# A change to a kernel

A Trainium2 kernel in Tile for eight cores. Each change is traced through the code before it is run; then its result is given, and at the end why.

## The inputs

From the reference program:

~~~python
kernel_name = 'mk_cond_seq_d2_seqx_r4_0ddc69'
~~~

The reference program's inputs, by name, type and shape, before any split over the cores:

~~~text
x: bfloat16 [4, 512, 256]
cond_1024: bfloat16 [4, 256]
L0_cond_ln1_w: bfloat16 [256]
L0_cond_ln1_b: bfloat16 [256]
L0_cond_ln2_w: bfloat16 [256]
L0_cond_ln2_b: bfloat16 [256]
L0_cond_wq: bfloat16 [256, 256]
L0_cond_bq: bfloat16 [256]
L0_cond_wk: bfloat16 [256, 256]
L0_cond_bk: bfloat16 [256]
L0_cond_wv: bfloat16 [256, 256]
L0_cond_bv: bfloat16 [256]
L0_cond_wo: bfloat16 [256, 256]
L0_cond_bo: bfloat16 [256]
L0_cond_wt_attn: bfloat16 [256, 512]
L0_cond_bt_attn: bfloat16 [512]
L0_cond_wt_ffn: bfloat16 [256, 512]
L0_cond_bt_ffn: bfloat16 [512]
L0_cond_w1: bfloat16 [256, 1024]
L0_cond_b1: bfloat16 [1024]
L0_cond_w2: bfloat16 [1024, 256]
L0_cond_b2: bfloat16 [256]
L1_cond_Wm: bfloat16 [256, 1536]
L1_cond_bm: bfloat16 [1536]
L1_cond_Lam_re: bfloat16 [64]
L1_cond_Lam_im: bfloat16 [64]
L1_cond_B_re: bfloat16 [64, 256]
L1_cond_B_im: bfloat16 [64, 256]
L1_cond_C_re: bfloat16 [256, 64]
L1_cond_C_im: bfloat16 [256, 64]
L1_cond_D_diag: bfloat16 [256]
L1_cond_log_step: bfloat16 [64]
L1_cond_Wc: bfloat16 [256, 512]
L1_cond_bc: bfloat16 [512]
L1_cond_W1: bfloat16 [256, 1024]
L1_cond_b1: bfloat16 [1024]
L1_cond_W2: bfloat16 [1024, 256]
L1_cond_b2: bfloat16 [256]
~~~

## The kernel

This version passes the check below.

~~~python
import contextlib
import ml_dtypes
import numpy as np
from concourse import bass, mybir
F32 = mybir.dt.float32
BF = mybir.dt.bfloat16
I32 = mybir.dt.int32
AF = mybir.ActivationFunctionType
ALU = mybir.AluOpType
AX = mybir.AxisListType
ENG = mybir.EngineType
EPS = 1e-5
MAGIC = 12582912.0
TWO_PI = float(2 * np.pi * (1 - 1e-6))
def input_shard_spec():
    return {
        "x": (("core_a", "core_b"), None, None),
        "cond_1024": (("core_a", "core_b"), None),
    }
def _consts():
    c = np.zeros((128, 450), np.float32)
    c[:, 0:128] = np.eye(128)
    for p in range(128):
        c[p, 128 + (p + 64) % 128] = 1.0
    c[0, 256:384] = 1.0
    for h in range(2):
        c[:, 384 + 32 * h:400 + 32 * h] = np.arange(1, 17)
        c[:, 400 + 32 * h:416 + 32 * h] = 16 * np.arange(16) + 256 * h
    c[0:64, 448] = 1.0
    c[64:, 448] = -1.0
    c[:, 449] = 1.0
    return c.astype(ml_dtypes.bfloat16)
def _selector():
    c = np.zeros((8, 2, 4, 128), np.float32)
    for r in range(8):
        c[r, r // 4, r % 4, :] = 1.0
    return c.reshape(8, 1024).astype(ml_dtypes.bfloat16)
def kernel(tc, ins, outs):
    nc = tc.nc
    out = outs[0]
    V, S, G, P = nc.vector, nc.scalar, nc.gpsimd, nc.tensor
    with contextlib.ExitStack() as es:
        sb = es.enter_context(tc.tile_pool(name="sb", bufs=1))
        wk2 = es.enter_context(tc.tile_pool(name="wk2", bufs=2))
        wk4 = es.enter_context(tc.tile_pool(name="wk4", bufs=4))
        PS = bass.MemoryType.PSUM
        psS = es.enter_context(tc.tile_pool(name="psS", bufs=4, space=PS))
        psT = es.enter_context(tc.tile_pool(name="psT", bufs=3, space=PS))
        psA = es.enter_context(tc.tile_pool(name="psA", bufs=1, space=PS))
        psM = psT
        wkp9 = es.enter_context(tc.tile_pool(name="wkp9", bufs=9))
        es.enter_context(tc.manual_schedule())
        def T(name, shape, dtype=F32):
            return sb.tile(shape, dtype, name=name)
        def wview(key):
            return ins[key][:, :].rearrange("(t p) n -> p t n", p=128)
        def rview(key, lo=0, n=None):
            r = ins[key][:] if n is None else ins[key][lo:lo + n]
            return r.rearrange("(o n) -> o n", o=1)
        def chunks(key, lo=0, n=None):
            r = ins[key][:] if n is None else ins[key][lo:lo + n]
            return r.rearrange("(t p) -> t p", p=128)
        cst = T("cst", [128, 450], BF)
        ident = cst[:, 0:128]
        swp = cst[:, 128:256]
        e0 = cst[:, 256:384]
        sg = cst[:, 448:449]
        RC1 = T("RC1", [128, 128], BF)
        RC2 = T("RC2", [128, 128], BF)
        BP = T("BP", [128, 1280], BF)
        SEL = T("SEL", [128, 2, 512], BF)
        BC = T("BC", [128, 2, 128], BF)
        wqp = T("wqp", [128, 2, 16, 32], BF)
        wkp = T("wkp", [128, 2, 16, 32], BF)
        V.memset(RC1[:], 0.0)
        V.memset(RC1[32:36, :].rearrange("p (j d) -> p j d", d=32)[:, :, 16:17], 1.0)
        V.memset(RC2[:], 0.0)
        ones1 = T("ones1", [1, 1], BF)
        V.memset(ones1[:], 1.0)
        mhalf = T("mhalf", [128, 2])
        V.memset(mhalf[:], -0.5)
        ebase = T("ebase", [128, 1])
        V.memset(ebase[:], float(np.e))
        hsel = T("hsel", [128, 2])
        V.memset(hsel[:, 0:1], 0.0)
        V.memset(hsel[:, 1:2], 1.0)
        V.memset(wqp[:], 0.0)
        V.memset(wkp[:], 0.0)
        V.memset(BP[:], 0.0)
        V.memset(BC[:], 0.0)
        G.memset(SEL[:], 0.0)
        x_sb = T("x_sb", [128, 4, 256], BF)
        cond_r = T("cond_r", [1, 256], BF)
        R3 = T("R3", [3, 64], BF)
        lam = T("lam", [128, 3])
        wta = T("wta", [128, 2, 512], BF)
        wk_s = T("wk_s", [128, 2, 256], BF)
        wq_s = T("wq_s", [128, 2, 256], BF)
        wv_s = T("wv_s", [128, 2, 256], BF)
        wo_s = T("wo_s", [128, 2, 256], BF)
        wtf = T("wtf", [128, 2, 512], BF)
        Wm_s = T("Wm_s", [128, 2, 1536], BF)
        Wc_s = T("Wc_s", [128, 2, 512], BF)
        w1_s = T("w1_s", [128, 2, 1024], BF)
        w2_s = T("w2_s", [128, 8, 256], BF)
        W1_s = T("W1_s", [128, 2, 1024], BF)
        W2_s = T("W2_s", [128, 8, 256], BF)
        Bst = T("Bst", [128, 256], BF)
        Cst = T("Cst", [128, 2, 3, 64], BF)
        B2_r = T("B2_r", [1, 256], BF)
        cdram = nc.inline_tensor(_consts(), name="cst_tab")
        sdram = nc.inline_tensor(_selector(), name="sel_tab")
        D = nc.sync.dma_start
        Dg = G.dma_start
        def padded(t):
            return t.rearrange("p (j d) -> p j d", d=32)[:, :, 0:16]
        D(out=x_sb[:], in_=ins["x"][0].rearrange("(t p) d -> p t d", p=128))
        S.dma_start(out=cond_r[:], in_=ins["cond_1024"][:, :])
        D(out=cst[:], in_=cdram[:, :])
        S.dma_start(out=wta[:], in_=wview("L0_cond_wt_attn"))
        Dg(out=RC1[64:68, :], in_=chunks("L0_cond_bt_attn"))
        Dg(out=RC1[68:70, :], in_=chunks("L0_cond_ln1_w"))
        Dg(out=RC1[70:72, :], in_=chunks("L0_cond_ln1_b"))
        D(out=wk_s[:], in_=wview("L0_cond_wk"))
        S.dma_start(out=wq_s[:], in_=wview("L0_cond_wq"))
        D(out=padded(RC1[0:4, :]), in_=ins["L0_cond_bq"][:].rearrange("(g j d) -> g j d", g=4, j=4))
        S.dma_start(out=padded(RC1[32:36, :]), in_=ins["L0_cond_bk"][:].rearrange("(g j d) -> g j d", g=4, j=4))
        for i, key in enumerate(("L1_cond_log_step", "L1_cond_Lam_im", "L1_cond_Lam_re")):
            D(out=R3[i:i + 1, :], in_=rview(key))
        D(out=wv_s[:], in_=wview("L0_cond_wv"))
        D(out=wtf[:], in_=wview("L0_cond_wt_ffn"))
        D(out=Wm_s[:], in_=wview("L1_cond_Wm"))
        D(out=Wc_s[:], in_=wview("L1_cond_Wc"))
        Dg(out=BP[0:1, 0:256], in_=rview("L0_cond_bv"))
        Dg(out=RC2[0:4, :], in_=chunks("L0_cond_bt_ffn"))
        Dg(out=RC2[4:14, :], in_=chunks("L1_cond_bm", 0, 1280))
        Dg(out=RC2[14:18, :], in_=chunks("L1_cond_bc"))
        D(out=RC2[18:20, :], in_=chunks("L0_cond_ln2_w"))
        D(out=RC2[20:22, :], in_=chunks("L0_cond_ln2_b"))
        D(out=RC2[22:24, :], in_=chunks("L1_cond_D_diag"))
        D(out=BP[0:1, 768:1024], in_=rview("L1_cond_bm", 1280, 256))
        D(out=W2_s[:], in_=wview("L1_cond_W2"))
        D(out=B2_r[:], in_=rview("L1_cond_b2"))
        D(out=Bst[0:64, :], in_=ins["L1_cond_B_re"][:, :])
        D(out=Bst[64:128, :], in_=ins["L1_cond_B_im"][:, :])
        D(out=Cst[:, :, 0, :], in_=wview("L1_cond_C_re"))
        D(out=Cst[:, :, 1, :], in_=wview("L1_cond_C_im"))
        D(out=wo_s[:], in_=wview("L0_cond_wo"))
        D(out=BP[0:1, 256:512], in_=rview("L0_cond_bo"))
        D(out=w1_s[:], in_=wview("L0_cond_w1"))
        D(out=BC[0:8, 0, :], in_=chunks("L0_cond_b1"))
        D(out=SEL[0:8, :, :].rearrange("p a b -> p (a b)"), in_=sdram[:, :])
        D(out=w2_s[:], in_=wview("L0_cond_w2"))
        D(out=BP[0:1, 512:768], in_=rview("L0_cond_b2"))
        D(out=W1_s[:], in_=wview("L1_cond_W1"))
        D(out=BC[0:8, 1, :], in_=chunks("L1_cond_b1"))
        half_v = V.partition_id() & 1
        half_g = G.partition_id() & 1
        half_pe = P.partition_id() & 1
        slot = V.partition_id() & 6
        hm = T("hm", [128, 1])
        Ms = T("Ms", [128, 8, 128], BF)
        G.memset(Ms[:], 0.0)
        Vau = T("Vau", [128, 4, 16, 17], BF)
        G.memset(Vau[:, :, :, 16:17], 1.0)
        S.preload_act_table_set("trig_and_small")
        rv = T("rv", [128, 8, 2])
        evs = [T(f"ev{q}", [128, 8, 256], BF) for q in range(2)]
        yo = [T(f"yo{q}", [128, 256], BF) for q in range(2)]
        cc = es.enter_context(tc.collective(replica_groups=[list(range(8))], shared_outs=[rv[:], evs[0][:], evs[1][:]], sems=3))
        def gts(o, a, s1, op0, s2=None, op1=None, eng=None):
            eng = eng or G
            if op1 is None:
                eng.tensor_scalar(out=o, in0=a, scalar1=s1, scalar2=None, op0=op0)
            else:
                eng.tensor_scalar(out=o, in0=a, scalar1=s1, scalar2=s2, op0=op0, op1=op1)
        def gtt(o, a, b, op, eng=None):
            (eng or G).tensor_tensor(out=o, in0=a, in1=b, op=op)
        mv1 = T("mv1", [128, 4, 2])
        rs1 = T("rs1", [128, 4])
        ve1 = T("ve1", [128, 4])
        xh = T("xh", [128, 4, 256], BF)
        tps = psT.tile([128, 8], F32, name="tps", tag="T")
        for c in range(2):
            P.matmul(tps[:, c:c + 1], cond_r[0:1, c * 128:(c + 1) * 128], ones1[:], start=True, stop=True)
        tT = T("tT", [128, 2], BF)
        S.copy(tT[:], tps[:, 0:2])
        for b in range(2):
            for t in (2 * b, 2 * b + 1):
                st = wk4.tile([128, 6], F32, name="st")
                V.bn_stats(out=st[:], in_=x_sb[:, t, :])
                V.bn_aggr(out=mv1[:, t, :], in_=st[:])
            gts(ve1[:, 2 * b:2 * b + 2], mv1[:, 2 * b:2 * b + 2, 1], EPS, ALU.add, eng=V)
            gtt(rs1[:, 2 * b:2 * b + 2], ve1[:, 2 * b:2 * b + 2], mhalf[:, 0:2], ALU.pow)
        c1p = psT.tile([128, 8], F32, name="c1p", tag="T")
        for i in range(4):
            for k in range(2):
                P.matmul(c1p[:, i:i + 1], wta[:, k, i * 128:(i + 1) * 128], tT[:, k:k + 1], start=(k == 0), stop=(k == 1))
        r1p = psT.tile([128, 128], BF, name="r1p", tag="T")
        P.transpose(r1p[:], RC1[:], ident)
        r1 = T("r1", [128, 72])
        S.copy(r1[:], r1p[:, 0:72])
        lmp = psA.tile([128, 4], F32, name="lmp", tag="A")
        for o in (0, 64):
            P.matmul(lmp[o:o + 64, 0:3], R3[:], cst[0:3, 0:3], start=True, stop=True)
        S.copy(lam[:], lmp[:, 0:3])
        md1 = T("md1", [128, 4])
        m1 = T("m1", [128, 4])
        tmp1 = T("tmp1", [128, 2])
        bq4 = T("bq4", [128, 4])
        bkc = r1[:, 32:36]
        V.tensor_tensor(out=md1[:], in0=c1p[:, 0:4], in1=r1[:, 64:68], op=ALU.add)
        V.tensor_copy(out=wkp[:, :, :, 0:16], in_=wk_s[:].rearrange("p t (h d) -> p t h d", d=16))
        V.scalar_tensor_tensor(out=m1[:, 0:2], in0=md1[:, 2:4], scalar=1.0, in1=r1[:, 68:70], op0=ALU.add, op1=ALU.mult)
        V.scalar_tensor_tensor(out=tmp1[:], in0=md1[:, 2:4], scalar=1.0, in1=r1[:, 70:72], op0=ALU.add, op1=ALU.mult)
        V.tensor_copy(out=wqp[:, :, :, 0:16], in_=wq_s[:].rearrange("p t (h d) -> p t h d", d=16))
        V.tensor_tensor(out=m1[:, 2:4], in0=tmp1[:], in1=md1[:, 0:2], op=ALU.add)
        dtc = T("dtc", [128, 1])
        th = T("th", [128, 1])
        ph = T("ph", [128, 2, 32])
        phr = T("phr", [128, 2, 32])
        E = T("E", [128, 2, 32])
        cs1 = E[:, :, 0]
        lr, li = lam[:, 2:3], lam[:, 1:2]
        lrc = T("lrc", [128, 1])
        it1 = T("it1", [128, 256])
        gtt(dtc[:], ebase[:], lam[:, 0:1], ALU.pow)
        gts(th[:], li, dtc[:], ALU.mult, float(1.0 / (2 * np.pi)), ALU.mult)
        gts(ph[:, 1, :], cst[:, bass.ds(half_g * 32 + 384, 32)], th[:], ALU.mult)
        gts(ph[:, 0, :], ph[:, 1, :], 0.25, ALU.add)
        gts(phr[:], ph[:], MAGIC, ALU.add, MAGIC, ALU.subtract)
        gtt(ph[:], ph[:], phr[:], ALU.subtract)
        gtt(lrc[:], lr, dtc[:], ALU.mult)
        gts(bq4[:], r1[:, 0:4], 0.25, ALU.mult)
        xnT = T("xnT", [128, 2, 512], BF)
        tps_ = []
        wrm = psT.tile([128, 512], F32, name="wrm", tag="T")
        for b in range(2):
            tp = psS.tile([128, 2, 256], BF, name=f"tp1_{b}", tag="S")
            if b == 0:
                for i in range(4):
                    P.matmul(wrm[:], cst[:, 0:128], x_sb[:, 2:4, :].rearrange("p a b -> p (a b)"), start=True, stop=True)
            for t in (2 * b, 2 * b + 1):
                V.tensor_scalar(out=xh[:, t, :], in0=x_sb[:, t, :], scalar1=mv1[:, t, 0:1], scalar2=rs1[:, t:t + 1],
                                op0=ALU.subtract, op1=ALU.mult)
                for d in range(2):
                    P.transpose(tp[:, d, (t % 2) * 128:(t % 2 + 1) * 128], xh[:, t, d * 128:(d + 1) * 128], ident)
            cs_ = slice(b * 256, b * 256 + 256)
            S.activation(xnT[:, 0, cs_], tp[:, 0, :], AF.Identity, scale=m1[:, 0:1], bias=m1[:, 2:3])
            tps_.append((tp, cs_))
        for tp, cs_ in tps_:
            V.tensor_scalar(out=xnT[:, 1, cs_], in0=tp[:, 1, :], scalar1=m1[:, 1:2], scalar2=m1[:, 3:4], op0=ALU.mult, op1=ALU.add)
        QT = T("QT", [128, 4, 256], BF)
        KA = T("KA", [128, 4, 512], BF)
        QA = T("QA", [128, 8, 128], BF)
        def proj(g, qeng):
            kp = psT.tile([128, 512], F32, name=f"kp{g}", tag="T")
            qp = psT.tile([128, 256], F32, name=f"qp{g}", tag="T")
            for k in range(2):
                P.matmul(kp[:], wkp[:, k, 4 * g:4 * g + 4, :].rearrange("p h d -> p (h d)"), xnT[:, k, :], start=(k == 0), stop=(k == 1))
            for k in range(2):
                P.matmul(qp[:], wqp[:, k, 4 * g:4 * g + 4, :].rearrange("p h d -> p (h d)"),
                         xnT[:, k, bass.ds(half_pe * 256, 256)], start=(k == 0), stop=(k == 1))
            S.activation(KA[:, g, :], kp[:], AF.Identity, bias=bkc[:, g:g + 1])
            if qeng is V:
                V.tensor_scalar(out=QT[:, g, :], in0=qp[:], scalar1=0.25, scalar2=bq4[:, g:g + 1], op0=ALU.mult, op1=ALU.add)
            else:
                S.activation(QT[:, g, :], qp[:], AF.Identity, scale=0.25, bias=bq4[:, g:g + 1])
        def vproj(tt):
            vp = psT.tile([128, 2, 256], F32, name=f"vp{tt}", tag="T")
            for i in range(2):
                t = 2 * tt + i
                P.matmul(vp[:, i, :], e0, BP[:, 0:256], start=True, stop=False)
                for k in range(2):
                    P.matmul(vp[:, i, :], xnT[:, k, t * 128:(t + 1) * 128], wv_s[:, k, :], start=False, stop=(k == 1))
            S.copy(Vau[:, 2 * tt:2 * tt + 2, :, 0:16], vp[:].rearrange("p t (h d) -> p t h d", d=16))
        def smm(u, js):
            qt, g = u // 4, u % 4
            for j in js:
                p = slice(32 * j, 32 * j + 32)
                s = psS.tile([128, 512], F32, name=f"s{u}_{j}", tag="S")
                P.matmul(s[:], QT[p, g, qt * 128:(qt + 1) * 128], KA[p, g, :], start=True, stop=True)
                sbank[(u, j)] = s
        def smax(u, js=range(4)):
            for j in js:
                V.tensor_reduce(out=Ms[:, u, 32 * j + 16:32 * j + 17], in_=sbank.pop((u, j))[:], axis=AX.X, op=ALU.max, negate=True)
        sbank = {}
        def aug(u, lo=0, hi=128, warm=2):
            qt, g = u // 4, u % 4
            qa = psT.tile([128, 512], F32, name=f"qa{u}_{lo}", tag="T")
            for i in range(warm):
                P.matmul(qa[:], ident, KA[:, g, :], start=True, stop=True)
            P.matmul(qa[:, 0:128], ident, QT[:, g, qt * 128:(qt + 1) * 128], start=True, stop=False)
            P.matmul(qa[:, 0:128], Ms[:, u, :], ident, start=False, stop=True)
            S.copy(QA[lo:hi, u, :], qa[lo:hi, 0:128])
        def scores(u, j0):
            g = u % 4
            Ts = [psT.tile([128, 4, 128], F32, name=f"T{u}_{j0 + i}", tag="T") for i in range(2)]
            for k in range(4):
                for i in range(2):
                    p = slice(32 * (j0 + i), 32 * (j0 + i) + 32)
                    P.matmul(Ts[i][:, k, :], KA[p, g, k * 128:(k + 1) * 128], QA[p, u, :], start=True, stop=True)
            for i in range(2):
                PT = wkp9.tile([128, 4, 128], BF, name="PT")
                S.activation(PT[:], Ts[i][:], AF.Exp)
                pts[(u, j0 + i)] = PT
        pts = {}
        def av(u, js):
            qt, g = u // 4, u % 4
            if A[qt] is None:
                A[qt] = psA.tile([128, 16, 17], F32, name=f"A{qt}", tag="A")
            for j in js:
                h = 4 * g + j
                PT = pts.pop((u, j))
                for k in range(4):
                    P.matmul(A[qt][:, h, :], PT[:, k, :], Vau[:, k, h, :], start=(k == 0), stop=(k == 3))
        A = [None, None]
        md = T("md", [128, 18])
        q1 = T("q1", [128, 18])
        m2 = T("m2", [128, 4])
        m4 = T("m4", [128, 4])
        diagG = T("diagG", [128, 2, 128], BF)
        diagD = T("diagD", [128, 2, 128], BF)
        CS = T("CS", [128, 2, 256])
        Crp = T("Crp", [128, 2, 256], BF)
        rc = T("rc", [128, 1])
        BT = T("BT", [128, 2, 256], BF)
        Wc1 = T("Wc1", [128, 256], BF)
        Wc2 = T("Wc2", [128, 256], BF)
        W2g = T("W2g", [128, 8, 256], BF)
        zl = T("zl", [128, 256])
        Pl = T("Pl", [128, 2, 256], BF)
        uT = T("uT", [128, 2, 256], BF)
        Y = [None, None]
        def ln_a(Yt):
            st = wk4.tile([128, 6], F32, name="st")
            V.bn_stats(out=st[:], in_=Yt[:])
            mv = wk4.tile([128, 2], F32, name="mv")
            V.bn_aggr(out=mv[:], in_=st[:])
            ve = wk4.tile([128, 1], F32, name="ve")
            gts(ve[:], mv[:, 1:2], EPS, ALU.add, eng=V)
            rs = wk4.tile([128, 1], F32, name="rs")
            gtt(rs[:], ve[:], mhalf[:, 0:1], ALU.pow)
            return mv, rs
        def ln_b(Yt, mr):
            xa = wk2.tile([128, 256], BF, name="xa")
            V.tensor_scalar(out=xa[:], in0=Yt[:], scalar1=mr[0][:, 0:1], scalar2=mr[1][:], op0=ALU.subtract, op1=ALU.mult)
            return xa
        def tr_mm(xa, name):
            tp = psS.tile([128, 2, 128], BF, name=name, tag="S")
            for d in range(2):
                P.transpose(tp[:, d, :], xa[:, d * 128:(d + 1) * 128], ident)
            return tp
        def tr_ev(tp, dst, scale, bias, act):
            for d in range(2):
                if act and d == 1:
                    S.activation(dst[:, d, :], tp[:, d, :], AF.Identity, scale=scale[:, d:d + 1], bias=bias[:, d:d + 1])
                else:
                    V.tensor_scalar(out=dst[:, d, :], in0=tp[:, d, :], scalar1=scale[:, d:d + 1], scalar2=bias[:, d:d + 1],
                                    op0=ALU.mult, op1=ALU.add)
        def ffn_pre(lay, q, name, warm=0):
            F = psT.tile([128, 4, 128], F32, name=f"{name}_{q}", tag="T")
            Ff = F[:].rearrange("p a b -> p (a b)")
            for i in range(warm):
                P.matmul(Ff, ident, KA[:, 0, :], start=True, stop=True)
            P.matmul(Ff, BC[:, lay, :], SEL[:, q, :], start=True, stop=True)
            return F
        def ffn_up(F, hn, w1, q):
            for i in range(4):
                f = 4 * q + i
                for k in range(2):
                    P.matmul(F[:, i, :], w1[:, k, f * 128:(f + 1) * 128], hn[:, k, :], start=False, stop=(k == 1), skip_group_check=True)
        def gelu(hT, F, q, func):
            S.activation(hT[:, q], F[:], func)
        def ffn_dn(hT, q, w2, bcol, Yt):
            if q == 0:
                P.matmul(Yt[:], e0, BP[:, bcol:bcol + 256], start=False, stop=False, skip_group_check=True)
            for i in range(4):
                f = 4 * q + i
                P.matmul(Yt[:], hT[:, q, i, :], w2[:, f, :], start=False, stop=(f == 7), skip_group_check=True)
        def y_init(qt):
            Y[qt] = psS.tile([128, 256], F32, name=f"Y{qt}", tag="S")
            P.matmul(Y[qt][:], ident, x_sb[:, bass.ds(half_pe * 2 + qt, 1), :].rearrange("p a b -> p (a b)"), start=True, stop=False)
            P.matmul(Y[qt][:], e0, BP[:, 256:512], start=False, stop=False)
        def ot_ev(tp, qt):
            oT = wk2.tile([128, 2, 128], BF, name="oT")
            V.tensor_copy(out=oT[:], in_=tp[:])
            for k in range(2):
                P.matmul(Y[qt][:], oT[:, k, :], wo_s[:, k, :], start=False, stop=(k == 1))
        def s5_up(qt):
            qs = slice(qt * 128, (qt + 1) * 128)
            up = psS.tile([128, 2, 128], F32, name=f"up{qt}", tag="S")
            for i in range(2):
                for k in range(2):
                    P.matmul(up[:, i, :], BT[:, k, i * 128:(i + 1) * 128], uT[:, k, qs], start=(k == 0), stop=(k == 1))
            return up
        def s5_rot(up, qt):
            qs = slice(qt * 128, (qt + 1) * 128)
            t12 = wk2.tile([128, 2, 128], F32, name="t12")
            V.tensor_tensor(out=t12[:], in0=up[:], in1=CS[:, :, qs], op=ALU.mult)
            return t12
        def s5_scan(t12, qt):
            qs = slice(qt * 128, (qt + 1) * 128)
            w = wk2.tile([128, 128], F32, name="w")
            V.tensor_tensor(out=w[:], in0=t12[:, 0, :], in1=t12[:, 1, :], op=ALU.add)
            V.tensor_tensor_scan(out=zl[:, qs], data0=rc[:].broadcast_to([128, 128]), data1=w[:],
                                 initial=(0.0 if qt == 0 else zl[:, 127:128]), op0=ALU.mult, op1=ALU.add)
        def s5_out(qt):
            qs = slice(qt * 128, (qt + 1) * 128)
            V.tensor_tensor(out=Pl[:, :, qs], in0=CS[:, :, qs],
                            in1=zl[:, qs].rearrange("p (o l) -> p o l", o=1).broadcast_to([128, 2, 128]), op=ALU.mult)
            Yt = Y[qt]
            for d in range(2):
                P.matmul(Yt[:, d * 128:(d + 1) * 128], uT[:, d, qs], diagD[:, d, :], start=False, stop=False, skip_group_check=True)
            P.matmul(Yt[:], Pl[:, 0, qs], Wc1[:], start=False, stop=False, skip_group_check=True)
            P.matmul(Yt[:], Pl[:, 1, qs], Wc2[:], start=False, stop=False, skip_group_check=True)
        def pre_exp():
            S.activation(rc[:], lrc[:], AF.Exp)
            rpow = T("rpow", [128, 256])
            S.activation(rpow[:], it1[:], AF.Exp, scale=lrc[:])
            return rpow
        def pre_cols():
            c2p = psM.tile([128, 18], F32, name="c2p", tag="T")
            def cv(i, W, c0):
                for k in range(2):
                    P.matmul(c2p[:, i:i + 1], W[:, k, c0:c0 + 128], tT[:, k:k + 1], start=(k == 0), stop=(k == 1))
            for i in range(4):
                cv(i, wtf, i * 128)
            for i in range(10):
                cv(4 + i, Wm_s, i * 128)
            for i in range(4):
                cv(14 + i, Wc_s, i * 128)
            c2r = T("c2r", [128, 18])
            S.copy(c2r[:], c2p[:])
            r2p = psM.tile([128, 128], BF, name="r2p", tag="T")
            P.transpose(r2p[:], RC2[:], ident)
            r2 = T("r2", [128, 24])
            S.copy(r2[:], r2p[:, 0:24])
            gtt(md[:], c2r[:], r2[:, 0:18], ALU.add)
            gts(q1[:], md[:], 1.0, ALU.add)
            gtt(m2[:, 0:2], q1[:, 2:4], r2[:, 18:20], ALU.mult)
            m2t = T("m2t", [128, 2])
            gtt(m2t[:], q1[:, 2:4], r2[:, 20:22], ALU.mult)
            gtt(m2[:, 2:4], m2t[:], md[:, 0:2], ALU.add)
            gtt(m4[:, 0:2], q1[:, 14:16], q1[:, 12:14], ALU.mult)
            m4t = T("m4t", [128, 2])
            gtt(m4t[:], q1[:, 12:14], md[:, 16:18], ALU.mult)
            gtt(m4[:, 2:4], m4t[:], md[:, 10:12], ALU.add)
            gD = T("gD", [128, 2])
            gtt(gD[:], md[:, 8:10], r2[:, 22:24], ALU.mult)
            gD_ref.append(gD)
        gD_ref = []
        def pre_diag():
            for d in range(2):
                gts(diagG[:, d, :], ident, md[:, 8 + d:9 + d], ALU.mult)
                gts(diagD[:, d, :], ident, gD_ref[0][:, d:d + 1], ALU.mult)
        def pre_tables(rpow):
            Ea = E[:, :, 16:32].rearrange("p c (a o) -> p c a o", o=1)
            Eb = E[:, :, 0:16].rearrange("p c (o b) -> p c o b", o=1)
            def ab(ca, cb):
                return Ea[:, ca].broadcast_to([128, 16, 16]), Eb[:, cb].broadcast_to([128, 16, 16])
            tq = T("tq", [128, 4, 256])
            for i, (ca, cb) in enumerate(((0, 0), (1, 1), (1, 0), (0, 1))):
                a, b = ab(ca, cb)
                gtt(tq[:, i, :].rearrange("p (a b) -> p a b", a=16), a, b, ALU.mult)
            gtt(CS[:, 0, :], tq[:, 0, :], tq[:, 1, :], ALU.subtract)
            gtt(CS[:, 1, :], tq[:, 2, :], tq[:, 3, :], ALU.add)
            rph = T("rph", [128, 256])
            gts(rph[:], rpow[:], hm[:], ALU.mult)
            for i in range(2):
                gtt(Crp[:, i, :], CS[:, i, :], rph[:], ALU.mult)
        def pre_B():
            nr = T("nr", [128, 2])
            gts(nr[:, 0:1], cs1[:, 0:1], rc[:], ALU.mult, -1.0, ALU.add)
            gts(nr[:, 1:2], cs1[:, 1:2], rc[:], ALU.mult)
            den = T("den", [128, 4])
            gtt(den[:, 0:1], lr, lr, ALU.mult)
            gtt(den[:, 1:2], li, li, ALU.mult)
            gtt(den[:, 2:3], den[:, 0:1], den[:, 1:2], ALU.add)
            rden = T("rden", [128, 1])
            V.reciprocal(out=rden[:], in_=den[:, 2:3])
            gg = T("gg", [128, 6])
            gtt(gg[:, 0:1], nr[:, 0:1], lr, ALU.mult)
            gtt(gg[:, 1:2], nr[:, 1:2], li, ALU.mult)
            gtt(gg[:, 0:1], gg[:, 0:1], gg[:, 1:2], ALU.add)
            gtt(gg[:, 2:3], nr[:, 1:2], lr, ALU.mult)
            gtt(gg[:, 3:4], nr[:, 0:1], li, ALU.mult)
            gtt(gg[:, 2:3], gg[:, 2:3], gg[:, 3:4], ALU.subtract)
            gre = T("gre", [128, 1])
            gim = T("gim", [128, 1])
            gtt(gre[:], gg[:, 0:1], rden[:], ALU.mult)
            gtt(gim[:], gg[:, 2:3], rden[:], ALU.mult)
            sgim = T("sgim", [128, 1])
            gtt(sgim[:], gim[:], sg, ALU.mult)
            ngre = T("ngre", [128, 1])
            gts(ngre[:], gre[:], sg, ALU.mult, -1.0, ALU.mult)
            Gb = T("Gb", [128, 256], BF)
            gt1 = T("gt1", [128, 4, 128])
            gts(gt1[:, 0, :], swp, sgim[:], ALU.mult)
            gts(gt1[:, 1, :], swp, ngre[:], ALU.mult)
            gts(gt1[:, 2, :], ident, gre[:], ALU.mult)
            gts(gt1[:, 3, :], ident, gim[:], ALU.mult)
            gtt(Gb[:].rearrange("p (a b) -> p a b", a=2), gt1[:, 0:2, :], gt1[:, 2:4, :], ALU.add)
            Gb_ref.append(Gb)
        Gb_ref = []
        def pre_B2():
            bp = psT.tile([128, 2, 256], F32, name="bp", tag="T")
            for d in range(2):
                P.matmul(bp[:, d, :], Bst[:, d * 128:(d + 1) * 128], Gb_ref[0][:], start=True, stop=True)
            V.tensor_copy(out=BT[:], in_=bp[:])
        def pre_C():
            sg2 = T("sg2", [128, 1])
            G.tensor_copy(out=Cst[:, :, 2, :], in_=Cst[:, :, 0, :])
            gts(sg2[:], sg, 2.0, ALU.mult)
            return sg2
        def pre_C2(sg2):
            wp = psT.tile([128, 2, 256], F32, name="wcp", tag="T")
            for i in range(2):
                for d in range(2):
                    P.matmul(wp[:, i, d * 128:(d + 1) * 128], Cst[:, d, i:i + 2, :].rearrange("p a b -> p (a b)"), diagG[:, d, :], start=True, stop=True)
            V.tensor_scalar(out=Wc1[:], in0=wp[:, 0, :], scalar1=sg2[:], scalar2=None, op0=ALU.mult)
            V.tensor_scalar(out=Wc2[:], in0=wp[:, 1, :], scalar1=-2.0, scalar2=None, op0=ALU.mult)
        def pre_gf():
            tTb = T("tTb", [128, 2, 128], BF)
            S.copy(tTb[:], tT[:].rearrange("p (k o) -> p k o", o=1).broadcast_to([128, 2, 128]))
            gfp = psT.tile([128, 256], F32, name="gfp", tag="T")
            P.matmul(gfp[:], e0, BP[:, 768:1024], start=True, stop=False)
            for k in range(2):
                P.matmul(gfp[:], tTb[:, k, :], Wm_s[:, k, 1280:1536], start=False, stop=(k == 1))
            gf = T("gf", [128, 256], BF)
            S.copy(gf[:], gfp[:])
            return gf
        def pre_W2(gf):
            for f in range(8):
                gtt(W2g[:, f, :], W2_s[:, f, :], gf[:], ALU.mult)
            gtt(BP[0:1, 1024:1280], B2_r[:], gf[0:1, :], ALU.mult)
        proj(0, V)
        S.activation(E[:], ph[:], AF.Sin, scale=TWO_PI)
        S.preload_act_table_set("exp_and_others")
        smm(0, (0, 1, 2, 3))
        smax(0)
        proj(1, S)
        vproj(0)
        vproj(1)
        G.iota(it1[:], pattern=[[1, 256]], base=1, channel_multiplier=0, allow_small_or_imprecise_dtypes=True)
        V.tensor_copy(out=hm[:], in_=hsel[:, bass.ds(half_v, 1)])
        smm(1, (0, 1))
        rpow = pre_exp()
        Asb = T("Asb", [128, 16, 17])
        rec0 = T("rec0", [128, 16])
        on0 = T("on0", [128, 16, 16], BF)
        for u in range(8):
            if u < 7:
                aug(u)
                smm(u + 1, (2, 3))
                smax(u + 1)
                scores(u, 0)
                if u < 2:
                    proj(u + 2, S)
                if u == 2:
                    pre_cols()
                    pre_B()
                if u == 3:
                    gf = pre_gf()
                    pre_tables(rpow)
                    pre_diag()
                    sg2 = pre_C()
                if u == 5:
                    S.copy(Asb[:], A[0][:])
                    V.reciprocal(out=rec0[:], in_=Asb[:, :, 16])
                    gtt(on0[:], Asb[:, :, 0:16], rec0[:].rearrange("p (h o) -> p h o", o=1).broadcast_to([128, 16, 16]), ALU.mult)
                    pre_W2(gf)
                scores(u, 2)
                if u < 6:
                    smm(u + 2, (0, 1))
                if u > 0:
                    if u == 5:
                        av(4, (0, 1))
                    av(u - 1, (2, 3))
                if u != 4:
                    av(u, (0, 1))
                if u == 6:
                    ot0 = psT.tile([128, 2, 128], BF, name="ot0", tag="T")
                    for d in range(2):
                        P.transpose(ot0[:, d, :], on0[:].rearrange("p h d -> p (h d)")[:, d * 128:(d + 1) * 128], ident)
            else:
                aug(u, 0, 64)
                scores(u, 0)
                av(6, (2, 3))
                aug(u, 64, 128, warm=1)
                scores(u, 2)
        y_init(0)
        ot_ev(ot0, 0)
        mr = ln_a(Y[0])
        av(7, (0, 1))
        pre_B2()
        x0 = ln_b(Y[0], mr)
        S.preload_act_table_set("gelu_and_others")
        hn0 = wk2.tile([128, 2, 128], BF, name="hn")
        tp = tr_mm(x0, "ha0")
        tr_ev(tp, hn0, m2[:, 0:2], m2[:, 2:4], False)
        av(7, (2, 3))
        rec1 = T("rec1", [128, 16])
        on1 = T("on1", [128, 16, 16], BF)
        V.reciprocal(out=rec1[:], in_=A[1][:, :, 16])
        V.tensor_tensor(out=on1[:], in0=A[1][:, :, 0:16], in1=rec1[:].rearrange("p (h o) -> p h o", o=1).broadcast_to([128, 16, 16]), op=ALU.mult)
        F0 = [ffn_pre(0, 0, "fa0"), None]
        ffn_up(F0[0], hn0, w1_s, 0)
        hT0 = wk2.tile([128, 2, 4, 128], BF, name="hT")
        gelu(hT0, F0[0], 0, AF.Gelu)
        y_init(1)
        ot1 = tr_mm(on1[:].rearrange("p h d -> p (h d)"), "ot1")
        F0[1] = ffn_pre(0, 1, "fa0")
        ffn_up(F0[1], hn0, w1_s, 1)
        gelu(hT0, F0[1], 1, AF.Gelu)
        ot_ev(ot1, 1)
        mr1 = ln_a(Y[1])
        ffn_dn(hT0, 0, w2_s, 512, Y[0])
        ffn_dn(hT0, 1, w2_s, 512, Y[0])
        x1 = ln_b(Y[1], mr1)
        F1 = [ffn_pre(0, q, "fa1", 2 * q) for q in range(2)]
        hn1 = wk2.tile([128, 2, 128], BF, name="hn")
        tp = tr_mm(x1, "ha1")
        tr_ev(tp, hn1, m2[:, 0:2], m2[:, 2:4], True)
        mr0 = ln_a(Y[0])
        hT1 = wk2.tile([128, 2, 4, 128], BF, name="hT")
        for q in range(2):
            ffn_up(F1[q], hn1, w1_s, q)
            gelu(hT1, F1[q], q, AF.Gelu)
        xb0 = ln_b(Y[0], mr0)
        tp = tr_mm(xb0, "ub0")
        tr_ev(tp, uT[:, :, 0:128], q1[:, 6:8], md[:, 4:6], False)
        up0 = s5_up(0)
        ffn_dn(hT1, 0, w2_s, 512, Y[1])
        ffn_dn(hT1, 1, w2_s, 512, Y[1])
        t12 = s5_rot(up0, 0)
        mr1 = ln_a(Y[1])
        s5_scan(t12, 0)
        xb1 = ln_b(Y[1], mr1)
        tp = tr_mm(xb1, "ub1")
        tr_ev(tp, uT[:, :, 128:256], q1[:, 6:8], md[:, 4:6], True)
        S.preload_act_table_set("gelu_apprx_tanh_and_others")
        up1 = s5_up(1)
        pre_C2(sg2)
        t12 = s5_rot(up1, 1)
        s5_scan(t12, 1)
        zin = T("zin", [128, 1])
        Pc = T("Pc", [128, 2, 256], BF)
        cc.remote_dma_broadcast_einops(rv[:], zl[:, 254:256], remote_sem=cc.sems[0], repeat="R p f -> S p R f")
        for qt in range(2):
            s5_out(qt)
        cc.wait_inc(cc.sems[0], 16, acquire=[rv[:]])
        V.tensor_copy(out=zin[:], in_=rv[:, bass.ds(slot, 1), 1:2].rearrange("p a b -> p (a b)"))
        for qt in range(2):
            qs = slice(qt * 128, (qt + 1) * 128)
            V.tensor_scalar(out=Pc[:, :, qs], in0=Crp[:, :, qs], scalar1=zin[:], scalar2=None, op0=ALU.mult)
        mrs = []
        for qt in range(2):
            qs = slice(qt * 128, (qt + 1) * 128)
            P.matmul(Y[qt][:], Pc[:, 0, qs], Wc1[:], start=False, stop=False, skip_group_check=True)
            P.matmul(Y[qt][:], Pc[:, 1, qs], Wc2[:], start=False, stop=True, skip_group_check=True)
            mrs.append(ln_a(Y[qt]))
        F = [[None, None], [None, None]]
        hT = [wk2.tile([128, 2, 4, 128], BF, name="hT") for _ in range(2)]
        F[0] = [ffn_pre(1, q, "fc0", 2) for q in range(2)]
        hns, xcs = [], []
        for qt in range(2):
            xcs.append(ln_b(Y[qt], mrs[qt]))
            hns.append(wk2.tile([128, 2, 128], BF, name="hn"))
        tp = tr_mm(xcs[0], "hc0")
        tr_ev(tp, hns[0], m4[:, 0:2], m4[:, 2:4], True)
        ffn_up(F[0][0], hns[0], W1_s, 0)
        tp = tr_mm(xcs[1], "hc1")
        tr_ev(tp, hns[1], m4[:, 0:2], m4[:, 2:4], True)
        gelu(hT[0], F[0][0], 0, AF.Gelu_apprx_tanh)
        ffn_up(F[0][1], hns[0], W1_s, 1)
        gelu(hT[0], F[0][1], 1, AF.Gelu_apprx_tanh)
        F[1][0] = ffn_pre(1, 0, "fc1")
        ffn_up(F[1][0], hns[1], W1_s, 0)
        gelu(hT[1], F[1][0], 0, AF.Gelu_apprx_tanh)
        F[1][1] = ffn_pre(1, 1, "fc1")
        ffn_dn(hT[0], 0, W2g, 1024, Y[0])
        ffn_dn(hT[0], 1, W2g, 1024, Y[0])
        ffn_up(F[1][1], hns[1], W1_s, 1)
        gelu(hT[1], F[1][1], 1, AF.Gelu_apprx_tanh)
        ffn_dn(hT[1], 0, W2g, 1024, Y[1])
        ffn_dn(hT[1], 1, W2g, 1024, Y[1])
        of = out[:, :, :].rearrange("b l d -> (b l) d").rearrange("(r t p) d -> p t r d", r=8, t=2)
        for qt in range(2):
            V.tensor_copy(out=yo[qt][:], in_=Y[qt][:])
            cc.remote_dma_broadcast_einops(evs[qt][:], yo[qt][:], remote_sem=cc.sems[1 + qt], repeat="R p f -> S p R f")
        for qt in range(2):
            cc.wait_inc(cc.sems[1 + qt], 16, acquire=[evs[qt][:]])
            nc.sync.dma_start(out=of[:, qt, :, :], in_=evs[qt][:])
~~~

## The check

Each version is built for the chip and then run in the instruction-level simulator with its race detector on. The run must end, and the outputs must be finite and agree with the reference within bounds. A version can fail by a data race, a semaphore race, a deadlock, NaN or inf, wrong values, a read of memory that it has not written, or a refusal by the build. The simulator fills memory that was never written with NaN and refuses most reads of bytes that still belong to an earlier tile. Tile gives a tile its slot at its first write; tiles of one tag take their slots in the order in which the code first writes them, while other ready work may be reordered; a deadlock over slots is found when the kernel is built.

## Change 1, to the kernel above

~~~diff
--- before.py
+++ after.py
@@ -131,10 +131,6 @@
         D(out=wtf[:], in_=wview("L0_cond_wt_ffn"))
         D(out=Wm_s[:], in_=wview("L1_cond_Wm"))
         D(out=Wc_s[:], in_=wview("L1_cond_Wc"))
-        Dg(out=BP[0:1, 0:256], in_=rview("L0_cond_bv"))
-        Dg(out=RC2[0:4, :], in_=chunks("L0_cond_bt_ffn"))
-        Dg(out=RC2[4:14, :], in_=chunks("L1_cond_bm", 0, 1280))
-        Dg(out=RC2[14:18, :], in_=chunks("L1_cond_bc"))
         D(out=RC2[18:20, :], in_=chunks("L0_cond_ln2_w"))
         D(out=RC2[20:22, :], in_=chunks("L0_cond_ln2_b"))
         D(out=RC2[22:24, :], in_=chunks("L1_cond_D_diag"))
@@ -160,10 +156,7 @@
         slot = V.partition_id() & 6
         hm = T("hm", [128, 1])
         Ms = T("Ms", [128, 8, 128], BF)
-        G.memset(Ms[:], 0.0)
         Vau = T("Vau", [128, 4, 16, 17], BF)
-        G.memset(Vau[:, :, :, 16:17], 1.0)
-        S.preload_act_table_set("trig_and_small")
         rv = T("rv", [128, 8, 2])
         evs = [T(f"ev{q}", [128, 8, 256], BF) for q in range(2)]
         yo = [T(f"yo{q}", [128, 256], BF) for q in range(2)]
@@ -185,6 +178,11 @@
             P.matmul(tps[:, c:c + 1], cond_r[0:1, c * 128:(c + 1) * 128], ones1[:], start=True, stop=True)
         tT = T("tT", [128, 2], BF)
         S.copy(tT[:], tps[:, 0:2])
+        wrm = psS.tile([128, 512], F32, name="wrm", tag="S")
+        def warmup(n):
+            for _ in range(n):
+                P.matmul(wrm[:], x_sb[:, 0, 0:128], x_sb[:, 2:4, :].rearrange("p a b -> p (a b)"), start=True, stop=True)
+        warmup(3)
         for b in range(2):
             for t in (2 * b, 2 * b + 1):
                 st = wk4.tile([128, 6], F32, name="st")
@@ -204,6 +202,7 @@
         for o in (0, 64):
             P.matmul(lmp[o:o + 64, 0:3], R3[:], cst[0:3, 0:3], start=True, stop=True)
         S.copy(lam[:], lmp[:, 0:3])
+        S.preload_act_table_set("trig_and_small")
         md1 = T("md1", [128, 4])
         m1 = T("m1", [128, 4])
         tmp1 = T("tmp1", [128, 2])
@@ -224,22 +223,26 @@
         lr, li = lam[:, 2:3], lam[:, 1:2]
         lrc = T("lrc", [128, 1])
         it1 = T("it1", [128, 256])
+        gts(bq4[:], r1[:, 0:4], 0.25, ALU.mult)
         gtt(dtc[:], ebase[:], lam[:, 0:1], ALU.pow)
         gts(th[:], li, dtc[:], ALU.mult, float(1.0 / (2 * np.pi)), ALU.mult)
         gts(ph[:, 1, :], cst[:, bass.ds(half_g * 32 + 384, 32)], th[:], ALU.mult)
         gts(ph[:, 0, :], ph[:, 1, :], 0.25, ALU.add)
         gts(phr[:], ph[:], MAGIC, ALU.add, MAGIC, ALU.subtract)
         gtt(ph[:], ph[:], phr[:], ALU.subtract)
+        G.memset(Ms[:], 0.0)
+        G.memset(Vau[:, :, :, 16:17], 1.0)
+        Dg(out=BP[0:1, 0:256], in_=rview("L0_cond_bv"))
+        Dg(out=RC2[0:4, :], in_=chunks("L0_cond_bt_ffn"))
+        Dg(out=RC2[4:14, :], in_=chunks("L1_cond_bm", 0, 1280))
+        Dg(out=RC2[14:18, :], in_=chunks("L1_cond_bc"))
         gtt(lrc[:], lr, dtc[:], ALU.mult)
-        gts(bq4[:], r1[:, 0:4], 0.25, ALU.mult)
         xnT = T("xnT", [128, 2, 512], BF)
         tps_ = []
-        wrm = psT.tile([128, 512], F32, name="wrm", tag="T")
         for b in range(2):
             tp = psS.tile([128, 2, 256], BF, name=f"tp1_{b}", tag="S")
             if b == 0:
-                for i in range(4):
-                    P.matmul(wrm[:], cst[:, 0:128], x_sb[:, 2:4, :].rearrange("p a b -> p (a b)"), start=True, stop=True)
+                warmup(3)
             for t in (2 * b, 2 * b + 1):
                 V.tensor_scalar(out=xh[:, t, :], in0=x_sb[:, t, :], scalar1=mv1[:, t, 0:1], scalar2=rs1[:, t:t + 1],
                                 op0=ALU.subtract, op1=ALU.mult)
@@ -253,19 +256,20 @@
         QT = T("QT", [128, 4, 256], BF)
         KA = T("KA", [128, 4, 512], BF)
         QA = T("QA", [128, 8, 128], BF)
-        def proj(g, qeng):
+        kps, qps = {}, {}
+        def proj(g, qtag):
             kp = psT.tile([128, 512], F32, name=f"kp{g}", tag="T")
-            qp = psT.tile([128, 256], F32, name=f"qp{g}", tag="T")
+            qp = (psA if qtag == "A" else psT).tile([128, 256], F32, name=f"qp{g}", tag=qtag)
             for k in range(2):
                 P.matmul(kp[:], wkp[:, k, 4 * g:4 * g + 4, :].rearrange("p h d -> p (h d)"), xnT[:, k, :], start=(k == 0), stop=(k == 1))
             for k in range(2):
                 P.matmul(qp[:], wqp[:, k, 4 * g:4 * g + 4, :].rearrange("p h d -> p (h d)"),
                          xnT[:, k, bass.ds(half_pe * 256, 256)], start=(k == 0), stop=(k == 1))
-            S.activation(KA[:, g, :], kp[:], AF.Identity, bias=bkc[:, g:g + 1])
-            if qeng is V:
-                V.tensor_scalar(out=QT[:, g, :], in0=qp[:], scalar1=0.25, scalar2=bq4[:, g:g + 1], op0=ALU.mult, op1=ALU.add)
-            else:
-                S.activation(QT[:, g, :], qp[:], AF.Identity, scale=0.25, bias=bq4[:, g:g + 1])
+            kps[g], qps[g] = kp, qp
+        def k_ev(g):
+            S.activation(KA[:, g, :], kps[g][:], AF.Identity, bias=bkc[:, g:g + 1])
+        def q_ev(g):
+            V.tensor_scalar(out=QT[:, g, :], in0=qps[g][:], scalar1=0.25, scalar2=bq4[:, g:g + 1], op0=ALU.mult, op1=ALU.add)
         def vproj(tt):
             vp = psT.tile([128, 2, 256], F32, name=f"vp{tt}", tag="T")
             for i in range(2):
@@ -285,25 +289,30 @@
             for j in js:
                 V.tensor_reduce(out=Ms[:, u, 32 * j + 16:32 * j + 17], in_=sbank.pop((u, j))[:], axis=AX.X, op=ALU.max, negate=True)
         sbank = {}
-        def aug(u, lo=0, hi=128, warm=2):
+        def aug(u, lo=0, hi=128):
             qt, g = u // 4, u % 4
-            qa = psT.tile([128, 512], F32, name=f"qa{u}_{lo}", tag="T")
-            for i in range(warm):
-                P.matmul(qa[:], ident, KA[:, g, :], start=True, stop=True)
-            P.matmul(qa[:, 0:128], ident, QT[:, g, qt * 128:(qt + 1) * 128], start=True, stop=False)
-            P.matmul(qa[:, 0:128], Ms[:, u, :], ident, start=False, stop=True)
-            S.copy(QA[lo:hi, u, :], qa[lo:hi, 0:128])
-        def scores(u, j0):
+            qa = psT.tile([128, 128], F32, name=f"qa{u}_{lo}", tag="T")
+            P.matmul(qa[:], ident, QT[:, g, qt * 128:(qt + 1) * 128], start=True, stop=False)
+            P.matmul(qa[:], Ms[:, u, :], ident, start=False, stop=True)
+            S.copy(QA[lo:hi, u, :], qa[lo:hi, :])
+        tt_ = {}
+        def sc_alloc(u, js):
+            for j in js:
+                tt_[(u, j)] = psT.tile([128, 4, 128], F32, name=f"T{u}_{j}", tag="T")
+        def sc_warm(u, j, n):
+            for _ in range(n):
+                P.matmul(tt_[(u, j)][:].rearrange("p a b -> p (a b)"), ident, KA[:, u % 4, :], start=True, stop=True)
+        def sc_mm(u, js):
             g = u % 4
-            Ts = [psT.tile([128, 4, 128], F32, name=f"T{u}_{j0 + i}", tag="T") for i in range(2)]
             for k in range(4):
-                for i in range(2):
-                    p = slice(32 * (j0 + i), 32 * (j0 + i) + 32)
-                    P.matmul(Ts[i][:, k, :], KA[p, g, k * 128:(k + 1) * 128], QA[p, u, :], start=True, stop=True)
-            for i in range(2):
+                for j in js:
+                    p = slice(32 * j, 32 * j + 32)
+                    P.matmul(tt_[(u, j)][:, k, :], KA[p, g, k * 128:(k + 1) * 128], QA[p, u, :], start=True, stop=True)
+        def sc_exp(u, js):
+            for j in js:
                 PT = wkp9.tile([128, 4, 128], BF, name="PT")
-                S.activation(PT[:], Ts[i][:], AF.Exp)
-                pts[(u, j0 + i)] = PT
+                S.activation(PT[:], tt_.pop((u, j))[:], AF.Exp)
+                pts[(u, j)] = PT
         pts = {}
         def av(u, js):
             qt, g = u // 4, u % 4
@@ -534,61 +543,90 @@
             for f in range(8):
                 gtt(W2g[:, f, :], W2_s[:, f, :], gf[:], ALU.mult)
             gtt(BP[0:1, 1024:1280], B2_r[:], gf[0:1, :], ALU.mult)
-        proj(0, V)
+        proj(0, "T")
+        k_ev(0)
+        q_ev(0)
         S.activation(E[:], ph[:], AF.Sin, scale=TWO_PI)
         S.preload_act_table_set("exp_and_others")
         smm(0, (0, 1, 2, 3))
-        smax(0)
-        proj(1, S)
+        proj(1, "A")
+        smax(0, (0, 1))
+        q_ev(1)
+        smax(0, (2, 3))
+        k_ev(1)
         vproj(0)
         vproj(1)
+        proj(2, "A")
         G.iota(it1[:], pattern=[[1, 256]], base=1, channel_multiplier=0, allow_small_or_imprecise_dtypes=True)
         V.tensor_copy(out=hm[:], in_=hsel[:, bass.ds(half_v, 1)])
-        smm(1, (0, 1))
-        rpow = pre_exp()
+        smm(1, (0, 1, 2))
         Asb = T("Asb", [128, 16, 17])
         rec0 = T("rec0", [128, 16])
         on0 = T("on0", [128, 16, 16], BF)
         for u in range(8):
             if u < 7:
                 aug(u)
-                smm(u + 1, (2, 3))
-                smax(u + 1)
-                scores(u, 0)
+                sc_alloc(u, (0, 1))
+                sc_warm(u, 0, 2)
+                smm(u + 1, (3,))
                 if u < 2:
-                    proj(u + 2, S)
-                if u == 2:
-                    pre_cols()
-                    pre_B()
-                if u == 3:
-                    gf = pre_gf()
-                    pre_tables(rpow)
-                    pre_diag()
-                    sg2 = pre_C()
+                    smax(u + 1, (0,))
+                    q_ev(u + 2)
+                    smax(u + 1, (1, 2, 3))
+                else:
+                    smax(u + 1)
+                sc_mm(u, (0, 1))
+                sc_exp(u, (0,))
+                if u == 0:
+                    k_ev(2)
+                sc_exp(u, (1,))
+                sc_alloc(u, (2,))
+                sc_mm(u, (2,))
+                sc_exp(u, (2,))
+                if u < 6:
+                    smm(u + 2, (0, 1))
+                sc_alloc(u, (3,))
+                sc_mm(u, (3,))
                 if u == 5:
                     S.copy(Asb[:], A[0][:])
                     V.reciprocal(out=rec0[:], in_=Asb[:, :, 16])
                     gtt(on0[:], Asb[:, :, 0:16], rec0[:].rearrange("p (h o) -> p h o", o=1).broadcast_to([128, 16, 16]), ALU.mult)
                     pre_W2(gf)
-                scores(u, 2)
+                sc_exp(u, (3,))
                 if u < 6:
-                    smm(u + 2, (0, 1))
+                    smm(u + 2, (2,))
                 if u > 0:
                     if u == 5:
                         av(4, (0, 1))
                     av(u - 1, (2, 3))
                 if u != 4:
                     av(u, (0, 1))
+                if u == 0:
+                    proj(3, "T")
+                    k_ev(3)
+                if u == 1:
+                    pre_cols()
+                    pre_B()
+                if u == 2:
+                    gf = pre_gf()
+                    rpow = pre_exp()
+                    pre_tables(rpow)
+                    pre_diag()
+                    sg2 = pre_C()
                 if u == 6:
                     ot0 = psT.tile([128, 2, 128], BF, name="ot0", tag="T")
                     for d in range(2):
                         P.transpose(ot0[:, d, :], on0[:].rearrange("p h d -> p (h d)")[:, d * 128:(d + 1) * 128], ident)
             else:
                 aug(u, 0, 64)
-                scores(u, 0)
+                sc_alloc(u, (0, 1))
+                sc_mm(u, (0, 1))
+                sc_exp(u, (0, 1))
                 av(6, (2, 3))
-                aug(u, 64, 128, warm=1)
-                scores(u, 2)
+                aug(u, 64, 128)
+                sc_alloc(u, (2, 3))
+                sc_mm(u, (2, 3))
+                sc_exp(u, (2, 3))
         y_init(0)
         ot_ev(ot0, 0)
         mr = ln_a(Y[0])
~~~

### Trace

1. Diff, hunk by hunk.
 - Hunks 1 and 2: four `Dg` loads (BP cols 0:256, RC2 rows 0:18), the Ms and Vau memsets and the trig preload leave their places.
 - Hunk 3: `wrm` moves to psS tag "S", with `warmup(3)` reading x_sb only.
 - Hunk 4: the trig preload follows `S.copy(lam...)`.
 - Hunk 5: `bq4` goes earlier on G; memsets and `Dg` loads reappear after the `ph` chain; `wrm` leaves psT; `warmup(3)` again inside b == 0.
 - Hunk 6: `proj` split into matmuls, `k_ev`, `q_ev`; qp may use psA tag "A".
 - Hunk 7: `aug` loses warm matmuls, qa becomes [128,128]; `scores` becomes `sc_alloc`, `sc_warm`, `sc_mm`, `sc_exp`.
 - Hunk 8: the main loop is reordered; `pre_exp` moves from before the loop to u == 2, `pre_cols`/`pre_B` to u == 1, the tables to u == 2.

2. Moved loads. `V.memset(BP[:], 0.0)` and `V.memset(RC2[:], 0.0)` still precede the loads. The first reader of BP cols 0:256 is `vproj(0)`, and the first reader of RC2 is `pre_cols`; both come later in the code, so Tile orders them behind the loads. `G.memset(Ms[:], 0.0)` precedes `smax(0, (0, 1))`, the first other writer of Ms. The Vau ones column precedes `av`. These close.

3. `bq4` earlier: it reads `r1[:, 0:4]`, written by `S.copy(r1[:], r1p[:, 0:72])` above. r1 is SBUF, so G may read it. Closed.

4. Trig preload later. S runs `S.copy` on tT, r1 and lam before any printed preload. The Trainium skill says copy sits in every set and that the compiler places a load before an activation that needs one. Sin on E still follows the trig preload, and `exp_and_others` follows Sin. No fault shown.

5. psS, four slots. First writes: wrm, tp1_0, tp1_1, s0_0 fill four. s0_1 needs a free slot: wrm's last access is the second `warmup(3)`, earlier in the code, so it is released. s0_2 and s0_3 take the tp1 slots after the xnT evictions. s1_0, s1_1, s1_2 follow all of `smax(0, ...)`. In trip u = 0, s1_3 takes the fourth; `smax(1,...)` frees all four; s2_0, s2_1, s2_2 come next, and s2_3 in u = 1. Four live at most. A middle trip, u = 4, repeats this with s5_3 and then s6_0..2; u = 6 writes only s7_3. Closed.

6. psA, one slot. lmp, qp1, qp2, A0. lmp is freed by the copy to lam. qp2 waits on `q_ev(1)`, which sits on V after `smax(0, (0, 1))`, whose matmuls lie before proj 1 on PE. A0 is first written by `av(0, (0, 1))`, after `q_ev(2)` within the same trip. No cycle.

7. psT, three slots, start. kp0, qp0, kp1 fill three; vp0 waits on `k_ev(0)`, vp1 on `q_ev(0)`, kp2 on `k_ev(1)`. All of those precede in code. In trip u = 0, kp2 is still held, qa0 takes vp0's slot, and T0_0 takes vp1's through `sc_warm`. Where does T0_1 go? `k_ev(2)` stands after `sc_exp(u, (0,))`, so if T0_1 had to take kp2's slot, PE would wait on S and S on T0_0's later matmuls. But qa0 is released by `S.copy(QA[lo:hi, u, :], ...)`, ahead of `sc_mm`. Allocation is from free slots rather than strict rotation: the unchanged tail holds Y0 in psS while many later "S" tiles pass through. So T0_1 takes qa0's slot. T0_2 follows `k_ev(2)`.

8. psT across u = 0 and 1. kp3 and qp3 take two slots; `k_ev(3)` frees one, and qp3 stays until `q_ev(3)`. qa1 and T1_0 use the other two, T1_1 comes after `q_ev(3)`. That V eviction waits only on proj 3 and s2_0. Later trips hold qa, T, T. At u = 7, each pair follows the copy of its qa. Closed.

9. Numerical effect of warm matmuls: `sc_warm` fills T_0's bank with `start=True`, then `sc_mm` overwrites all four 128-column blocks, each with `start=True`. No residue, and T_0 and T_1 are different banks, so two row groups never write one bank in an interleaved `sc_mm`. Closed.

10. QT and KA producers: `smm(2, (0, 1))` in u = 0 follows `q_ev(2)` and `k_ev(2)`; `smm(3, (0, 1))` in u = 1 follows `k_ev(3)` from u = 0 and `q_ev(3)`. `smm(1, ...)` follows `q_ev(1)`, `k_ev(1)`. Closed.

11. The moved `pre_exp`. It holds `S.activation(rc[:], lrc[:], AF.Exp)` and the write of rpow. Who reads rc? `s5_scan`, much later, and `pre_B`: `gts(nr[:, 0:1], cs1[:, 0:1], rc[:], ALU.mult, -1.0, ALU.add)` and `gts(nr[:, 1:2], cs1[:, 1:2], rc[:], ALU.mult)`. Is any other line writing rc? `rc = T("rc", [128, 1])` only declares it; no memset or DMA names it. So `pre_exp` is the only writer.

12. Walk the loop. u = 0: `proj(3, "T")`, `k_ev(3)`. u = 1: `pre_cols()`, then `pre_B()`, which issues the two reads of rc on G. u = 2: `gf = pre_gf()`, `rpow = pre_exp()`, so rc's first write is one trip after its read. Formerly `rpow = pre_exp()` stood ahead of the loop and covered `pre_B`. Dependencies follow code order, so the read cannot be ordered behind the later write; at best the write waits on the read. rc is read before anything has written it, and as a tile it has no slot at that point, since a slot comes with the first write.

13. Other moves around it: `pre_tables(rpow)` and `pre_diag` follow `pre_exp` and `pre_cols`; `gD_ref` is filled at u = 1; `pre_W2(gf)` at u = 5 follows gf; `it1` iota and `hm` precede the loop. Only rc is out of order.

14. Weighing: the slot questions of steps 5 to 8 close, and the warm-up matmuls are harmless. Step 12 is certain on every schedule: `pre_B` at u = 1 uses rc as a scalar before `pre_exp` at u = 2 writes it. If the read were let through, NaN would flow into nr, gg, Gb and BT and so into the output, but the unwritten read comes first. The forecast is a failure as a read of memory never written.

Verdict before the run: it reads memory that it has not written, or goes out of bounds (chance of passing: 3 in 100).

### Result

The version read memory that it had not written, or went out of bounds.

~~~text
concourse.bass_interp.WorkerFailure: Worker process crashed during simulation: 1 (exit code 1), 2 (exit code 1), 3 (exit code 1), 4 (exit code 1), 5 (exit code 1), 6 (exit code 1), 7 (exit code 1), 8 (exit code 1)
Worker 1 raised RuntimeError: Attempt to read data for sbuf tensor rc_328 (id: 78) accessed memory that's uninitialized
(The other workers' errors are in this exception's `raised`, and on stderr.)
~~~

## Trying a fix

Step 12 found this fault: `rc_328` is the tile `rc`, which `pre_B` reads at u == 1, one trip before `pre_exp` writes it. Worker 1 gives the read; all eight workers crashed. Calling `pre_exp` at u == 1 ahead of `pre_B` supplies the write.

~~~diff
--- before.py
+++ after.py
@@ -606,9 +606,9 @@
                     k_ev(3)
                 if u == 1:
+                    rpow = pre_exp()
                     pre_cols()
                     pre_B()
                 if u == 2:
                     gf = pre_gf()
-                    rpow = pre_exp()
                     pre_tables(rpow)
                     pre_diag()
~~~

The write of `rc` now precedes both reads in `pre_B`, and `rpow` still precedes `pre_tables`. `pre_exp` takes no PSUM slot, and its inputs `lrc` and `it1` are produced on G before the loop, so no new cycle arises. The exp table set is already loaded. The remaining risk is a fault in the reordered loop that the crash hid; steps 5 to 10 found none. Chance of passing: 88 in 100.

The patched version passed the check.

The run confirms that the write of `rc` now precedes its reads, with no further fault in the check; the patched version was not run on a chip. The patch cures the fault. It gives up one detail of the change: `pre_exp` no longer waits until u == 2, so S issues its two Exp activations before the copies in `pre_cols`. Moving `pre_B()` to u == 2 behind `pre_exp` is another place to mend; no run tested it.

## Why change 1 failed

The deciding rule comes from the check: a version can fail by a read of memory that it has not written, as it did here at the read of `rc`. Dependencies follow the order of the code, so a later write cannot serve an earlier read. Before the change, `rpow = pre_exp()` stood ahead of the loop and protected the `pre_B` of u == 2.

On hardware (not run) nothing would make the values right: by the code, `nr`, `Gb` and `BT` would be built from whatever bytes that SBUF held, not from this run's exp of `lrc`.

The trace in hindsight. The forecast was right, by the true cause. Step 12 decided it, from step 11's finding that `pre_exp` is the only writer.

Step 8, "Later trips hold qa, T, T", is incomplete as a count of tag "T": each trip writes a qa tile (two at u == 7) and four score tiles, u == 1 also writes `c2p` and `r2p`, u == 2 writes `gfp`, and `ot0` from u == 6 stays live through u == 7. Step 6's list for psA leaves out `A1`, which takes the one slot at u == 5 after `S.copy(Asb[:], A[0][:])`. Neither changes the verdict.

The slot doubts of steps 5 to 8 are settled: the build went through, and the patched version, with the same tiles, passed.

To carry over. When a change moves calls of helper functions between loop trips, list each tile that one helper writes through an outer name and another reads, and check that the writing call still stands earlier in the code.
